# A change to a kernel

A Trainium2 kernel in Tile. Each change is traced through the code before it is run; then its result is given, and at the end why.

## The inputs

From the reference program:

~~~python
kernel_name = 'mk_gnn_preln_d1_gnn_r8_e49cb8'
_drawn_inputs = setup_inputs
def setup_inputs(seed: int=0):
    np.random.seed(seed)
    _w = jnp.asarray
    def _rec_inputs():
        import jax
        import jax.numpy as jnp
        _gk = jax.random.key(seed)
        x = -0.0003713 + 1 * jax.random.normal(jax.random.fold_in(_gk, 1), (6250, 256), jnp.float32)
        src = jax.random.randint(jax.random.fold_in(_gk, 2), (100000,), 0, 6250, jnp.int32)
        dst = jax.random.randint(jax.random.fold_in(_gk, 3), (100000,), 0, 6250, jnp.int32)
        _o = jnp.argsort(dst, stable=True)
        src = src[_o]
        dst = dst[_o]
        return (x, src, dst)
    x, src, dst = _rec_inputs()
    def _L0_gnn_setup():
        import jax, jax.numpy as jnp
        import numpy as np
        N = 6250
        E = 100000
        C = 256
        NOUT = 64
        NL = 4
        def _glorot(key, shape):
            fan_in, fan_out = (shape[-2], shape[-1])
            lim = np.sqrt(6.0 / (fan_in + fan_out)).astype(np.float32)
            return jax.random.uniform(key, shape, jnp.float32, -lim, lim)
        key = jax.random.key(seed)
        ks = jax.random.split(key, 16)
        inp = {'x': jax.random.normal(ks[0], (N, C), jnp.float32), 'src': jax.random.randint(ks[1], (E,), 0, N, jnp.int32), 'dst': jax.random.randint(ks[2], (E,), 0, N, jnp.int32), 'W1s': _glorot(ks[3], (NL - 1, C, C)), 'b1s': jax.random.normal(ks[4], (NL - 1, C), jnp.float32) * 0.01, 'W2s': _glorot(ks[5], (NL - 1, C, C)), 'b2s': jax.random.normal(ks[6], (NL - 1, C), jnp.float32) * 0.01, 'W3s': _glorot(ks[7], (NL - 1, C, C)), 'b3s': jax.random.normal(ks[8], (NL - 1, C), jnp.float32) * 0.01, 'cW1': _glorot(ks[9], (C, C)), 'cb1': jax.random.normal(ks[10], (C,), jnp.float32) * 0.01, 'cW2': _glorot(ks[11], (C, NOUT)), 'cb2': jax.random.normal(ks[12], (NOUT,), jnp.float32) * 0.01, 'cW3': _glorot(ks[13], (NOUT, C)), 'cb3': jax.random.normal(ks[14], (C,), jnp.float32) * 0.01}
        return inp
    _L0_gnn_all = _L0_gnn_setup()
    _L0_gnn_in = {k: v for k, v in _L0_gnn_all.items() if k in ('W1s', 'b1s', 'W2s', 'b2s', 'W3s', 'b3s', 'cW1', 'cb1', 'cW2', 'cb2', 'cW3', 'cb3')}
    del _L0_gnn_all
    return {'x': x, 'src': src, 'dst': dst, 'L0_gnn_W1s': _L0_gnn_in['W1s'], 'L0_gnn_b1s': _L0_gnn_in['b1s'], 'L0_gnn_W2s': _L0_gnn_in['W2s'], 'L0_gnn_b2s': _L0_gnn_in['b2s'], 'L0_gnn_W3s': _L0_gnn_in['W3s'], 'L0_gnn_b3s': _L0_gnn_in['b3s'], 'L0_gnn_cW1': _L0_gnn_in['cW1'], 'L0_gnn_cb1': _L0_gnn_in['cb1'], 'L0_gnn_cW2': _L0_gnn_in['cW2'], 'L0_gnn_cb2': _L0_gnn_in['cb2'], 'L0_gnn_cW3': _L0_gnn_in['cW3'], 'L0_gnn_cb3': _L0_gnn_in['cb3']}
def setup_inputs(seed=0):
    import zlib
    import numpy as np
    out = dict(_drawn_inputs(seed))
    spreads = {}
    factors = {'x': 36.531,
     'L0_gnn_b1s': 64.0,
     'L0_gnn_b2s': 39.015,
     'L0_gnn_b3s': 29.823,
     'L0_gnn_cb1': 200.0,
     'L0_gnn_cb2': 200.0,
     'L0_gnn_cb3': 200.0}
    for name, (base, spread) in spreads.items():
        noise = np.random.default_rng([zlib.crc32(name.encode()), seed]).standard_normal(out[name].shape)
        drawn = base * np.exp(spread * noise) if base else spread * noise
        out[name] = jnp.asarray(drawn.astype(out[name].dtype))
    for name, factor in factors.items():
        out[name] = (out[name] * factor).astype(out[name].dtype)
    return out
~~~

## The kernel

This version passes the check below. Parts that the changes do not touch are left out, as marked.

~~~python
from contextlib import ExitStack
import concourse.bass as bass
import concourse.tile as tile
from concourse import mybir
from concourse.masks import make_identity
from concourse._compat import with_exitstack
F32 = mybir.dt.float32
I32 = mybir.dt.int32
U8 = mybir.dt.uint8
F32R = mybir.dt.float32r
BF16 = mybir.dt.bfloat16
AF = mybir.ActivationFunctionType
OP = mybir.AluOpType
PSUM = bass.MemoryType.PSUM
DRAM = bass.MemoryType.DRAM
P = 128
# ... lines 17 to 36 left out
):
    nc = tc.nc
    N, C = x.shape
    (E,) = src.shape
    NLAYER = W1s.shape[0]
    NOUT = cW2.shape[1]
    EPS = 1e-5
    KC = C // P
    NT = -(-N // P)
    LAST = N - (NT - 1) * P
    EC = -(-E // P)
    NB = NT + 1
# ... lines 49 to 55 left out
    dram = ctx.enter_context(tc.tile_pool(name="dram", bufs=1, space=DRAM))
# ... lines 57 to 73 left out
    def rows_io(ap, t0, n, sb, load):
        whole = n if t0 + n < NT or LAST == P else n - 1
        if whole:
            d = ap[t0 * P:(t0 + whole) * P, :].rearrange("(t p) c -> p t c", p=P)
            s = sb[:, :whole, :]
            nc.sync.dma_start(out=s if load else d, in_=d if load else s)
        if whole < n:
            d = ap[(t0 + whole) * P:N, :]
            s = sb[:LAST, whole, :]
            nc.sync.dma_start(out=s if load else d, in_=d if load else s)
# ... lines 84 to 91 left out
        for t0, n in groups:
# ... lines 93 to 107 left out
    with tc.tile_pool(name="prep", bufs=1) as prep, tc.tile_pool(
        name="norm", bufs=2
    ) as norm, tc.tile_pool(
        name="prep_ps", bufs=2, space=PSUM
    ) as pps, tc.tile_pool(name="prep_ps1", bufs=1, space=PSUM) as pps1:
# ... lines 113 to 142 left out
        ones_row = prep.tile([P, EC], F32, name="ones_row")
        nc.vector.memset(ones_row, 1.0)
        before_i = prep.tile([P, P], I32, name="before_i")
        nc.gpsimd.iota(before_i, pattern=[[1, P]], base=0, channel_multiplier=-1)
        before = prep.tile([P, P], F32, name="before")
        nc.vector.tensor_scalar(before, before_i, 0.0, None, op0=OP.is_gt)
        iota_t = prep.tile([P, NSLOT], F32, name="iota_t")
        nc.gpsimd.iota(iota_t, pattern=[[1, NSLOT]], base=0, channel_multiplier=0,
                       allow_small_or_imprecise_dtypes=True)
        eq = prep.tile([P, NB, EC], U8, name="eq")
        cnt = prep.tile([P, NB], F32, name="cnt")
        for b in range(NB):
            nc.vector.tensor_scalar(eq[:, b, :], hi, float(b), None, op0=OP.is_equal,
# ... lines 156 to 158 left out
        tiles_i = prep.tile([P, NB], I32, name="tiles_i")
        nc.vector.tensor_scalar(tiles_i, tot, float(P - 1), None, op0=OP.add)
        nc.vector.tensor_scalar(tiles_i, tiles_i, 7, None, op0=OP.arith_shift_right)
        tiles = prep.tile([P, NB], F32, name="tiles")
        nc.vector.tensor_copy(tiles, tiles_i)
        ends = prep.tile([P, NB], F32, name="ends")
        nc.vector.tensor_tensor_scan(ends, ones_row[:, :NB], tiles, 0.0, op0=OP.mult, op1=OP.add)
        base = prep.tile([P, NB], F32, name="base")
        nc.vector.tensor_sub(base, ends, tiles)
        nc.vector.tensor_scalar(base, base, float(P), -1.0, op0=OP.mult, op1=OP.add)
        prior = pps1.tile([P, NB], F32, name="prior")
        nc.tensor.matmul(prior, before, cnt, start=True, stop=True)
# ... lines 171 to 173 left out
        tt_i = prep.tile([P, 1], I32, name="tt_i")
        nc.vector.tensor_scalar(tt_i[:NB], tot_t[:NB], float(P - 1), None, op0=OP.add)
        nc.vector.tensor_scalar(tt_i[:NB], tt_i[:NB], 7, None, op0=OP.arith_shift_right)
        tt = prep.tile([P, 1], F32, name="tt")
        nc.vector.tensor_copy(tt[:NB], tt_i[:NB])
        start_t = pps1.tile([P, 1], F32, name="tot_t")
        nc.tensor.matmul(start_t[:NB], before[:NB, :NB], tt[:NB], start=True, stop=True)
        first = prep.tile([P, 1], F32, name="first")
        nc.vector.tensor_copy(first[:NB], start_t[:NB])
        begun = prep.tile([P, NSLOT], F32, name="begun")
        nc.vector.tensor_scalar(begun[:NT], iota_t[:NT], first[:NT, 0:1], None, op0=OP.is_ge)
        for s in range(0, NSLOT, 512):
# ... lines 186 to 188 left out
            nc.vector.tensor_scalar(off[:, s:s + w], row[:, :w], -1.0, float(C),
                                    op0=OP.add, op1=OP.mult)
        rank = prep.tile([P, EC], F32, name="rank")
        nc.vector.memset(rank, 0.0)
        for b in range(NB):
            run = pps.tile([P, EC], F32, name="run")
            nc.vector.tensor_tensor_scan(run, ones_row, eq[:, b, :], base[:, b:b + 1],
                                         op0=OP.mult, op1=OP.add)
            nc.vector.copy_predicated(rank, eq[:, b, :], run)
        slot = prep.tile([P, EC], I32, name="slot")
        nc.vector.tensor_copy(slot, rank)
        lane = prep.tile([P, EC], I32, name="lane")
        nc.vector.tensor_scalar(lane, slot, P - 1, None, op0=OP.bitwise_and)
        nc.vector.tensor_scalar(slot, slot, 7, None, op0=OP.arith_shift_right)
        addr = prep.tile([P, EC], I32, name="addr")
        nc.vector.scalar_tensor_tensor(addr, lane, float(NSLOT), slot, op0=OP.mult, op1=OP.add)
        scatters = []
        for c in range(EC):
# ... lines 207 to 212 left out
            tc.declare_no_dep(st.ins, group="scatter", reason="each edge has a slot of its own")
            tc.add_to_no_dep_group("scatter", st.ins)
            scatters.append(st.ins)
        norm_relu(norm)
        held = prep.tile([P, NSLOT], I32, name="held")
        ld = nc.sync.dma_start(out=held, in_=slots.rearrange("(p t) one -> p (t one)", p=P))
        for st in scatters:
            tc.add_manual_dep(
                ld.ins, st.name,
                mybir.DependencyInfo(mybir.DependencyClass.Sync, mybir.DependencyReason.DATA),
                reason="the scatters don't wait for each other",
            )
        nc.vector.tensor_scalar(idx, held, 7, None, op0=OP.arith_shift_right)
        held_lo = prep.tile([P, NSLOT], I32, name="held_lo")
# ... lines 227 to 247 left out
    for l in range(NLAYER):
        layers.append((
# ... lines 250 to 257 left out
    work = ctx.enter_context(tc.tile_pool(name="work", bufs=2))
    gath = ctx.enter_context(tc.tile_pool(name="gath", bufs=24))
    hots = ctx.enter_context(tc.tile_pool(name="hots", bufs=AHEAD + 4))
    ps_e = ctx.enter_context(tc.tile_pool(name="ps_e", bufs=3, space=PSUM))
    ps_m = ctx.enter_context(tc.tile_pool(name="ps_m", bufs=5, space=PSUM))
    def aggregate(table):
        rows, hot, at = {}, {}, {}
        def ready(j):
            rows[j] = gath.tile([P, C], F32, name="rows")
            nc.gpsimd.indirect_dma_start(
                out=rows[j], out_offset=None, in_=table[:, :],
# ... lines 269 to 272 left out
        with tc.manual_schedule(engines={mybir.EngineType.DVE}):
            for j in range(AHEAD):
                ready(j)
            for j in range(NTILE):
# ... lines 277 to 284 left out
                nc.tensor.matmul(sums, hot.pop(j), rows.pop(j), start=True, stop=True)
# ... lines 286 to 298 left out
    def mlp(weights, mid, table):
        w1, b1, w2, b2, w3, b3 = weights
        for t0, n in groups:
# ... lines 302 to 311 left out
            if table is None:
# ... lines 313 to 316 left out
            for i in range(0, n, 2):
                m = min(2, n - i)
                ps = ps_m.tile([P, 2, C], F32, name="ps")
                for q in range(m):
                    cols = slice((i + q) * P, (i + q + 1) * P)
                    if table is None:
# ... lines 323 to 327 left out
                if table is None:
# ... lines 329 to 332 left out
            if table is None:
                rows_io(out, t0, n, o, False)
            else:
                rows_io(table, t0, n, acc3[:, t0:t0 + n, :], False)
# ... lines 337 to 362 left out
):
    nc = tc.nc
    N, C = x.shape
    (E,) = src.shape
    NLAYER = W1s.shape[0]
    NOUT = cW2.shape[1]
    EPS = 1e-5
    KC = C // P
    NT = -(-N // P)
    LAST = N - (NT - 1) * P
    GD = 4
    NSUB = 2 * NT
    GSUB = 64 // GD
    HW = NT * GD
    STEP = 64
    assert NT <= STEP and STEP * GD <= 256
    W = 512
    AHEAD = 3
    BATCH = 4
    Q = P // 4
    T = 16
# ... lines 384 to 387 left out
    CH = 7
    assert NT % CH == 0
    EB = -(-E // P)
    NEAR = 10 * P
    EC = 892
    FULL = 112
    REST = E - FULL * EC
    assert NSUB < P and 96 <= FULL < P and FULL % 16 == 0 and 0 < REST <= EC - P
# ... lines 396 to 406 left out
    assert sorted(made) == sorted(place_of) and sum(gone[-3]) == panels[0][0] and gone[-2] == panels[-1] and all(n == gone[0][1] for _, n in gone[:-1]) and sorted(
# ... lines 408 to 414 left out
    assert sorted(b for o in over for b in o) == sorted(own) and max(map(len, over)) == 4
# ... lines 416 to 418 left out
    dram = ctx.enter_context(tc.tile_pool(name="dram", bufs=1, space=DRAM))
# ... lines 420 to 426 left out
    idx = const.tile([P, left[NQ]], I32, name="idx")
    late_at = const.tile([P, NO], I32, name="late_at")
    late_ends = const.tile([P, NO, 2], I32, name="late")
# ... lines 430 to 440 left out
    ends_d = dram.tile([1, 2 * (E + P)], I32, name="ends_d")
    w31d = [dram.tile([P, (KC + 1) * C], F32, name=f"w31_{l}") for l in range(NLAYER)]
    mats = [dram.tile([P, NT // CH, n, CH * P], U8, name=f"mat{p}") for p, (_, n) in enumerate(stock)]
    def rows_io(ap, t0, n, sb, load, queue=nc.sync):
        done = []
        whole = n if t0 + n < NT or LAST == P else n - 1
        if whole:
            d = ap[t0 * P:(t0 + whole) * P, :].rearrange("(t p) c -> p t c", p=P)
            s = sb[:, :whole, :]
            done.append(queue.dma_start(out=s if load else d, in_=d if load else s))
        if whole < n:
            for r0, r1 in ((0, LAST // 16 * 16), (LAST // 16 * 16, LAST)):
                d = ap[(t0 + whole) * P + r0:(t0 + whole) * P + r1, :]
                s = sb[r0:r1, whole, :]
                done.append(queue.dma_start(out=s if load else d, in_=d if load else s))
        return done
# ... lines 457 to 461 left out
    def load_biases(pool):
        R = 3 * NLAYER + 2
        rows = pool.tile([R, C], F32, name="brows", bufs=1)
        nc.gpsimd.memset(rows, 0.0)
        r = 0
        for ap in (b1s, cb1, b2s, b3s, cb2):
            n, c = ap.shape if len(ap.shape) == 2 else (1, ap.shape[0])
            nc.sync.dma_start(out=rows[r:r + n, :c], in_=ap if len(ap.shape) == 2
                                else ap.rearrange("(o c) -> o c", o=1))
            if c < P:
                nc.sync.dma_start(out=rows[r:r + n, c:2 * c], in_=ap.rearrange("(o c) -> o c", o=1))
            r += n
        bias = const.tile([P, KC, R], F32, name="bias")
        def turn():
            ps = ps_m.tile([P, W], F32, name="ps")
            for k in range(KC):
                nc.tensor.transpose(ps[:, k * R:(k + 1) * R], rows[:, k * P:(k + 1) * P],
                                    ident[:R, :R])
            return lambda: nc.scalar.copy(bias, ps[:, :KC * R].rearrange("p (k r) -> p k r", k=KC))
        n = NLAYER + 1
        return turn, ([bias[:, :, l] for l in range(n)],
                      [bias[:, :, n + l] for l in range(NLAYER)] + [bias[:, :, R - 1]],
                      [bias[:, :, n + NLAYER + l] for l in range(NLAYER)])
    def fused(pool, w3_aps, w1_aps, turn, b3):
# ... lines 486 to 490 left out
        yield
        def turn_w3(k, box):
# ... lines 493 to 495 left out
            return lambda: nc.scalar.copy(box["w3t"][:, k, :], ps[:, :C])
        def times(i, l, box):
# ... lines 498 to 503 left out
            return lambda: nc.scalar.copy(box["w"][:, i, :], ps[:, :C])
# ... lines 505 to 510 left out
        for l in range(NLAYER):
            box = dict(w3=w3, w1=w1)
            box["w3t"] = pool.tile([P, KC, C], F32, name="w3t", bufs=1)
            yield
            shut()
            open_copies.extend(turn_w3(k, box) for k in range(KC))
            yield
            shut()
            w3 = left_of(l + 1)
            box["w"] = pool.tile([P, KC + 1, C], F32, name="w31", bufs=1)
            open_copies.extend(times(i, l, box) for i in range(KC))
            yield
            shut()
            open_copies.append(times(KC, l, box))
            w1 = right_of(l + 1)
# ... lines 526 to 532 stand in the diff
            tc.add_manual_dep(
                ins.ins, what[0],
                mybir.DependencyInfo(mybir.DependencyClass.Sync,
                                     mybir.DependencyReason.DATA),
                reason=reason,
            )
    def ask(n):
        for _ in range(min(n, len(asks))):
            to, e, at = asks.pop(0)
# ... lines 542 to 545 left out
            after(got, "edges are asked for a few at a time")
    def look(pool):
# ... lines 548 to 551 left out
        assert FR < FP and (EB - FR * FC) % (FP - FR) == 0 and (EB - FR * FC) // (FP - FR) <= FC
        firsts_i = pool.tile([P, FC], I32, name="firsts_i", bufs=1)
        nc.vector.memset(firsts_i, FAR)
        with nc.allow_non_contiguous_dma(reason="each tile's first destination"):
# ... lines 556 to 559 left out
        lows = pool.tile([P, NSUB], F32, name="near", bufs=1)
        nc.gpsimd.iota(lows, pattern=[[64, NSUB]], base=0, channel_multiplier=0,
                       allow_small_or_imprecise_dtypes=True)
        R = FULL + 1
# ... lines 564 to 566 left out
        run = pool.tile([P, EC + 1], I32, name="run", bufs=1)
        srcs = pool.tile([P, EC], I32, name="srcs", bufs=1)
        nc.vector.memset(run[96:], FAR)
        nc.gpsimd.memset(srcs[96:], 0)
        for e, to, m in ((dst, run, EC + 1), (src, srcs, EC)):
            nc.scalar.dma_start(out=to[:FULL, :m], in_=bass.AP(tensor=e.tensor, offset=e.offset,
                                                              ap=[[EC, FULL], [1, m]]))
            nc.scalar.dma_start(out=to[FULL:R, :REST],
                                in_=e[FULL * EC:E].rearrange("(o e) -> o e", o=1))
        yield
        low = pool.tile([P, 1], F32, name="low", bufs=1)
        nc.gpsimd.iota(low, pattern=[[0, 1]], base=0, channel_multiplier=64,
# ... lines 579 to 598 left out
        for c in range(FC):
            nc.tensor.matmul(ps[:NSUB, 0:1], under[:FP, c, :], ones[:FP, 0:1], start=(c == 0),
                             stop=(c == FC - 1))
        def store(to, of, rest):
            of = of.rearrange("p e t -> p (e t)")
            cut = 2 * FULL * EC
            nc.scalar.dma_start(out=to[0:1, :cut].rearrange("o (p x) -> (o p) x", p=FULL),
                                in_=of[:FULL])
# ... lines 607 to 619 stand in the diff
        nc.vector.tensor_scalar(at[:NSUB], at[:NSUB], 0.0, float(E - NEAR), op0=OP.max, op1=OP.min)
        at_i = pool.tile([P, 1], I32, name="at_i", bufs=1)
        nc.vector.tensor_copy(at_i[:NSUB], at[:NSUB])
        near_i = pool.tile([P, NEAR], I32, name="near_i", bufs=1)
        nc.gpsimd.indirect_dma_start(
# ... lines 625 to 630 stand in the diff
        yield
        names = pool.tile([P, NO, 4], F32, name="names", bufs=1)
        nc.gpsimd.memset(names, float(NSUB))
        for k, o in enumerate(over):
            nc.gpsimd.iota(names[:, k, :len(o)], pattern=[[1, len(o)]], base=o[0],
                           channel_multiplier=0, allow_small_or_imprecise_dtypes=True)
        lane = pool.tile([P, 1], F32, name="lane", bufs=1)
        nc.gpsimd.iota(lane, pattern=[[0, 1]], base=0, channel_multiplier=1,
                       allow_small_or_imprecise_dtypes=True)
        place_i = pool.tile([P, NQ, PW], I32, name="hi", bufs=1)
        for q, (b, _) in enumerate(gone):
            nc.gpsimd.iota(place_i[:, q, :], pattern=[[1, PW]], base=T * b, channel_multiplier=0)
        halves = pool.tile([P, 3], I32, name="halves", bufs=1)
        nc.gpsimd.iota(halves[:, 0:1], pattern=[[0, 1]], base=0, channel_multiplier=1)
        nc.vector.tensor_scalar(halves[:, 1:2], halves[:, 0:1], 1, None, op0=OP.arith_shift_right)
# ... lines 646 to 649 left out
        nc.vector.tensor_copy(block, halves[:, 1:2])
        nc.vector.tensor_scalar(since, halves[:, 1:2], float(T), None, op0=OP.mult)
        nc.vector.tensor_scalar(even, halves[:, 2:3], -1.0, 1.0, op0=OP.mult, op1=OP.add)
        for q, (b, _) in enumerate(gone):
            nc.gpsimd.iota(place[:, q:q + 1], pattern=[[0, 1]], base=T * P * b,
                           channel_multiplier=P, allow_small_or_imprecise_dtypes=True)
        node = pool.tile([P, GSUB, NSUB - S0], F32, name="chunk", bufs=1)
        nc.gpsimd.iota(node, pattern=[[STEP * GD, GSUB], [STEP * 64, NSUB - S0]],
# ... lines 658 to 667 stand in the diff
        starts = pool.tile([NSUB, GSUB], I32, name="starts", bufs=1)
        under = junk.rearrange("p (q e) -> p q e", q=GSUB + 1)
        shape = [NSUB, GSUB + 1, NEAR // FINE]
        nc.vector.tensor_tensor(under[:NSUB], near[:NSUB, None, ::FINE].to_broadcast(shape),
                                steps[:NSUB, :, None].to_broadcast(shape), OP.is_lt)
        rough = pool.tile([P, GSUB + 1], F32, name="rough", bufs=1)
        nc.vector.tensor_reduce(rough[:NSUB], under[:NSUB], axis=mybir.AxisListType.X, op=OP.add)
        nc.vector.tensor_scalar(rough[:NSUB], rough[:NSUB], float(FINE), float(-FINE), op0=OP.mult,
# ... lines 676 to 678 left out
        nc.vector.tensor_scalar(starts, rough[:NSUB, :GSUB], float(E - P), 2.0, op0=OP.min,
                                op1=OP.mult)
        parts_of = [(0, 6), (6, 6), (12, 4)]
        assert sum(n for _, n in parts_of) == GSUB
        taken = {}
        def windows(i):
            q0, n = parts_of[i]
            w = taken[i] = pool.tile([P, n, P, 2], F32, name="split", bufs=2)
            for q in range(n):
                asks.append((w[:NSUB, q].rearrange("p e t -> p (e t)"), split_d,
# ... lines 689 to 691 left out
        yield
        for i in range(len(EXACT)):
            nc.scalar.activation(junk2[:NSUB], near[:NSUB], AF.Sign, bias=edge[:NSUB, i:i + 1],
                                 accum_out=less[:NSUB, i:i + 1])
            if i != 1:
                yield
        nc.vector.tensor_scalar(less[:NSUB], less[:NSUB], -0.5, float(NEAR // 2), op0=OP.mult,
                                op1=OP.add)
        nc.vector.tensor_scalar(first[:NSUB], less[:NSUB], at[:NSUB, 0:1], None, op0=OP.add)
        NV = 3 + len(CUTS)
        both = pool.tile([P, NV], F32, name="both", bufs=1)
        sel = pool.tile([P, NQ, PW], F32, name="srcs", bufs=1)
        some = pool.tile([P, NQ, PW], F32, name="junk", bufs=1)
        nc.vector.tensor_scalar(both[:NSUB, 0:1], first[:NSUB, 0:1], even[:NSUB, 0:1], None,
                                op0=OP.mult)
        nc.vector.tensor_scalar(both[:NSUB, 1:2], low[:NSUB], even[:NSUB, 0:1], None, op0=OP.mult)
        nc.vector.tensor_scalar(both[:NSUB, 4:6], less[:NSUB, 1:3], less[:NSUB, 0:1], None,
                                op0=OP.subtract)
        nc.vector.tensor_scalar(both[:NSUB, 2:4], both[:NSUB, 4:6], even[:NSUB, 0:1], None,
                                op0=OP.mult)
        nc.vector.tensor_tensor(more[:NSUB], both[:NSUB, 5:6], both[:NSUB, 4:5], OP.subtract)
        nc.vector.scalar_tensor_tensor(both[:NSUB, 4:5], more[:NSUB], even[:NSUB, 0:1],
                                       both[:NSUB, 4:5], op0=OP.mult, op1=OP.add)
        nc.vector.tensor_scalar(some[:NSUB], place_i[:NSUB], since[:NSUB, 0:1], float(T - 1),
                                op0=OP.subtract, op1=OP.is_le)
        nc.vector.tensor_scalar(sel[:NSUB], place_i[:NSUB], since[:NSUB, 0:1], 0.0,
                                op0=OP.subtract, op1=OP.is_ge)
        nc.vector.tensor_tensor(sel[:NSUB], sel[:NSUB], some[:NSUB], OP.mult)
        begin_size = pool.tile([P, 2, NO, 4], F32, name="begins", bufs=1)
        for i, c in enumerate((0, 5)):
            nc.vector.tensor_scalar(begin_size[:NSUB, i], names[:NSUB], block[:NSUB, 0:1],
                                    both[:NSUB, c:c + 1], op0=OP.is_equal, op1=OP.mult)
        yield
# ... lines 725 to 738 left out
        short = float((T - own[NT - 1]) * P)
        nc.vector.tensor_scalar(begins[:, k, i:i + 1], begins[:, k, i:i + 1], short, None,
                                op0=OP.subtract)
        nc.vector.tensor_scalar(rest[:, k, i:i + 1], rest[:, k, i:i + 1], short, None, op0=OP.add)
        nc.vector.tensor_scalar(rest, rest, float(-T * P), 0.0, op0=OP.add, op1=OP.max)
# ... lines 744 to 748 left out
        nc.vector.tensor_scalar(rest, rest, float(P), None, op0=OP.is_gt)
        nc.vector.tensor_reduce(wrong[:, 5:6], rest, axis=mybir.AxisListType.XY, op=OP.max)
        part = pool.tile([P, NQ], F32, name="part", bufs=1)
        nc.vector.scalar_tensor_tensor(part[:PW], spread[:PW, :, 1], float(-T), spread[:PW, :, 0],
                                       op0=OP.mult, op1=OP.add)
        nc.vector.tensor_tensor(part[:PW], part[:PW], place[:PW], OP.add)
        from_i = pool.tile([P, NQ], I32, name="from_i", bufs=1)
        nc.vector.tensor_scalar(from_i[:PW], part[:PW], float(E), 2.0, op0=OP.min, op1=OP.mult)
        base = pool.tile([P, NQ], F32, name="base", bufs=1)
        nc.vector.tensor_scalar(base[:PW], spread[:PW, :, 1], -1.0, None, op0=OP.add)
        gds = pool.tile([P, NQ, P, 2], I32, name="near_i", bufs=1)
        for q, (_, n) in enumerate(gone):
            asks.append((gds[:n * T, q].rearrange("p e t -> p (e t)"), ends_d,
                         from_i[:n * T, q:q + 1]))
        yield
        def divided(i):
# ... lines 765 to 770 stand in the diff
                    for k in range(m):
                        nc.tensor.transpose(ps[:, k * NSUB:(k + 1) * NSUB],
                                            w[:NSUB, k0 + k, :, j], ident[:NSUB, :NSUB])
                    v = ps[:, :m * NSUB].rearrange("p (q s) -> p q s", q=m)[:, :, S0:]
                    cut = slice(q0 + k0, q0 + k0 + m)
                    if j:
                        nc.scalar.copy(o[:, cut, :], v)
# ... lines 778 to 791 stand in the diff
        nc.vector.tensor_reduce(wrong[:R, 0:1], down[:R], axis=mybir.AxisListType.X, op=OP.max)
        yield
        size = pool.tile([P, GSUB], F32, name="size", bufs=1)
        nc.vector.tensor_tensor(size[:NSUB], rough[:NSUB, 1:], rough[:NSUB, :GSUB], OP.subtract)
        nc.vector.tensor_scalar(size[:NSUB], size[:NSUB], float(P - FINE), None, op0=OP.is_gt)
        nc.vector.tensor_reduce(wrong[:NSUB, 1:2], size[:NSUB], axis=mybir.AxisListType.X,
                                op=OP.max)
        nc.vector.tensor_scalar(wrong[:NSUB, 2:3], less[:NSUB, 2:], float(NEAR), None,
                                op0=OP.is_ge)
        nc.vector.scalar_tensor_tensor(wrong[:NSUB, 2:3], first[:NSUB, 2:], float(E),
                                       wrong[:NSUB, 2:3], op0=OP.is_lt, op1=OP.mult)
        nc.vector.scalar_tensor_tensor(begins, begins, float(T * P), since4, op0=OP.add,
                                       op1=OP.subtract)
        nc.vector.tensor_tensor(rest[:, :, 1:], begins[:, :, 1:], begins[:, :, :3], OP.subtract)
        nc.vector.tensor_copy(rest[:, :, 0], begins[:, :, 0])
        nc.vector.scalar_tensor_tensor(rest, since4, lane[:, 0:1], rest, op0=OP.is_le, op1=OP.mult)
        nc.vector.tensor_reduce(begins[:, :, 0], rest, axis=mybir.AxisListType.X, op=OP.add)
        nc.vector.tensor_scalar(begins[:, :, 0], begins[:, :, 0], lane[:, 0:1], float(E - 1),
                                op0=OP.add, op1=OP.min)
        nc.vector.tensor_scalar(late_at, begins[:, :, 0], 2.0, None, op0=OP.mult)
        off = spread[:, :, 2:2 + len(CUTS)]
        for i, (c0, c1) in enumerate(CUTS):
            nc.vector.tensor_scalar(off[:PW, :, i], off[:PW, :, i],
                                    float((c0 + c1) * P // 2), 2.0 / ((c1 - c0) * P),
                                    op0=OP.subtract, op1=OP.mult)
        nc.vector.tensor_tensor(off[:PW], off[:PW], off[:PW], OP.mult)
        nc.vector.tensor_scalar(off[:PW], off[:PW], 1.0004, None, op0=OP.is_gt)
        for w, (q0, q1) in ((3, (0, NQ - 1)), (4, (NQ - 1, NQ))):
            rows = gone[q0][1] * T
            nc.vector.tensor_reduce(wrong[:rows, w:w + 1], off[:rows, q0:q1, :],
                                    axis=mybir.AxisListType.XY, op=OP.max)
        yield
        ask(len(asks))
        yield
        fd = pool.tile([P, NQ, P], F32, name="run", bufs=1)
        fs = pool.tile([P, NQ, P], F32, name="near", bufs=1)
        for q0, q1 in ((0, NQ - 1), (NQ - 1, NQ)):
            r = gone[q0][1] * T
            nc.vector.tensor_tensor(fd[:r, q0:q1], gds[:r, q0:q1, :, 0],
                                    base[:r, q0:q1, None].to_broadcast([r, q1 - q0, P]),
                                    OP.subtract)
            nc.scalar.copy(fs[:r, q0:q1], gds[:r, q0:q1, :, 1])
        yield
        for t, o in ((fs, idx), (fd, rel)):
# ... lines 836 to 839 left out
            if o is idx:
# ... lines 841 to 848 left out
        pending.append(places)
        yield
# ... lines 851 to 855 left out
        nc.vector.tensor_reduce(amiss, bad[:1, :6], axis=mybir.AxisListType.X, op=OP.add)
        nc.vector.tensor_scalar(good, amiss, 0.0, None, op0=OP.is_equal)
    def normed(pool, ps_t, ps_z):
        G, LEAD = 6, 4
        w1 = load_w("w1_0", W1s[0], pool, nc.scalar, bufs=1)
        each = {}
        rstd = pool.tile([P, NT], F32, name="rstd", bufs=1)
        shift = pool.tile([P, NT], F32, name="shift", bufs=1)
# ... lines 864 to 886 stand in the diff
                both = pool.tile([P, G, 2], F32, name="pair", bufs=2)
                nc.vector.tensor_tensor(apart[:, :m], v[:, :m, 1], v[:, :m, 4], OP.subtract)
                nc.vector.tensor_tensor(both[:, :m, :], v[:, :m, 1:3], v[:, :m, 4:6], OP.add)
                nc.vector.scalar_tensor_tensor(apart[:, :m], apart[:, :m], float(C // 4),
                                               apart[:, :m], op0=OP.mult, op1=OP.mult)
                nc.vector.tensor_tensor(both[:, :m, 1], both[:, :m, 1], apart[:, :m], OP.add)
                std = pool.tile([P, G], F32, name="std", bufs=2)
                nc.scalar.activation(std[:, :m], both[:, :m, 1], AF.Sqrt, bias=eps, scale=1.0 / C)
                stds.append((s, t0, m, std, both))
        def settle(s):
            while stds and stds[0][0] <= s:
                _, t0, m, std, both = stds.pop(0)
                nc.vector.reciprocal(rstd[:, t0:t0 + m], std[:, :m])
                nc.vector.scalar_tensor_tensor(shift[:, t0:t0 + m], both[:, :m, 0], -0.5,
                                               rstd[:, t0:t0 + m], op0=OP.mult, op1=OP.mult)
        def scale(s):
            i0, n = pairs[s]
            h[s] = pool.tile([P, 2, C], F32, name="h", bufs=2)
            for i in range(i0, i0 + n):
                nc.scalar.activation(h[s][:, i - i0, :], xs[i // G * G][:, i % G, :], AF.Relu,
                                     bias=shift[:, i:i + 1], scale=rstd[:, i:i + 1])
        def turn(s):
            n = pairs[s][1]
            hs = h.pop(s)
            pt = ps_t.tile([P, W], F32, name="agg")
# ... lines 912 to 916 left out
            nc.scalar.copy(ht[s][:, :, :n * P],
                           pt.rearrange("p (c n) -> p c n", c=KC)[:, :, :n * P])
        def times(s):
            n = pairs[s][1]
            t = ht.pop(s)
            zp[s] = ps_z.tile([P, W], F32, name="bp")
# ... lines 923 to 926 left out
            paced[:] = [mm.ins.name]
        def out(s):
            i0, n = pairs[s]
# ... lines 930 to 932 left out
            copy = nc.scalar.copy if s % 3 == 1 else nc.vector.tensor_copy
            copy(o, zp.pop(s)[:, :n * C].rearrange("p (i c) -> p i c", c=C))
        def four(s):
            if s % 2 == 0 and s + 1 < len(pairs):
                return None
            i0 = pairs[s - s % 2][0]
            return i0, pairs[s][0] + pairs[s][1] - i0, s - s % 2
        def high(s):
            if four(s):
                i0, n, k = four(s)
                nc.scalar.copy(XY[:, i0:i0 + n, :C], zs[k][:, :n, :])
        def low(s):
            if four(s):
                i0, n, k = four(s)
                nc.vector.tensor_tensor(XY[:, i0:i0 + n, C:], zs[k][:, :n, :],
                                        XY[:, i0:i0 + n, :C].bitcast(F32), OP.subtract)
        def keep(s):
# ... lines 950 to 983 stand in the diff
            turn_biases, (b1, b2, b3) = load_biases(prep)
# ... lines 985 to 999 stand in the diff
                next(rows)
                ask(2)
                if i in STAGES:
                    next(looked, None)
            for _ in rows:
                pass
            for _ in ahead_w:
                pass
            for _ in looked:
                pass
            still = ps_t.tile([P, W], F32, name="agg")
            for _ in range(8):
                nc.tensor.matmul(still, XY[:, 1, :P], XY[:, 0, :], start=True, stop=True)
        work = ctx.enter_context(tc.tile_pool(name="work", bufs=1))
# ... lines 1014 to 1032 left out
        pairs = {}
        def pair(hots, k):
            if k < len(batches):
                s = batches[k][0]
                pairs[s] = hots.tile([P, 2, GSUB, 2], BF16, name="pairs", bufs=3)
                nc.scalar.copy(pairs[s], clT[:, :, :, s - S0, None].to_broadcast([P, 2, GSUB, 2]))
# ... lines 1039 to 1044 left out
        def low_hot(hots, k):
            if k < len(batches):
                s, q0 = batches[k]
                lo = hots.tile([P, BATCH, P], BF16, name="lo", bufs=2)
                one_hot(lo, lanes, pairs[s][:, 1, q0:q0 + BATCH, :], P)
                hot[k] = [lo]
        def high_hot(hots, k):
            if k < len(batches):
                s, q0 = batches[k]
                hi = hots.tile([P, BATCH, HW], BF16, name="hi", bufs=2)
                one_hot(hi, cols, pairs[s][:, 0, q0:q0 + BATCH, :], HW)
                hot[k].append(hi)
        def build(hots, ats, ps_b):
            each = GSUB // BATCH
# ... lines 1059 to 1063 left out
            for k, (s, q0) in enumerate(batches):
# ... lines 1065 to 1068 left out
                if q0 == 0:
                    pair(hots, k + each)
                for q in range(0, BATCH, 2):
# ... lines 1072 to 1080 left out
                    if step % 2 or step <= 2 * PRE:
                        nc.scalar.copy(o, v)
# ... lines 1083 to 1093 left out
                    yield
        CHUNKS = [0, 1, 3, 4, 5, 6, 2]
        assert 4 // panels[0][1] == 1 and sorted(CHUNKS) == [*range(NT // CH)]
# ... lines 1097 to 1110 left out
        def later(n, fn):
            due.append((now[0] + n, fn))
        def job(first, last, fn):
            jobs.append((now[0] + first, now[0] + last, fn))
        queue, lock = [], [0]
        def step(visit):
            g = queue[0]
            rush = any(o["hurry"] for o in queue)
            first, last = g["first"], g["last"]
            if rush:
                first = min(first, g["since"] + 3)
            if now[0] < max(first, free[0]) or not (visit or last <= now[0] or rush):
# ... lines 1123 to 1127 left out
            if g["steps"]:
                g["first"], g["last"] = now[0] + g["far"], now[0] + g["far"] + (0 if g["brisk"] else SPAN)
            else:
                queue.pop(0)
        def tick(layer):
            now[0] += 1
            run = [f for t, f in due if t <= now[0]]
            due[:] = [(t, f) for t, f in due if t > now[0]]
            for f in run:
                f()
            visit = layer.meets()
            for task in list(jobs):
                first, last, fn = task
                if max(first, lock[0]) <= now[0] and (visit or last <= now[0]):
# ... lines 1142 to 1150 left out
        def split(l, j, m, z):
            fresh.update((l + 1, k) for k in range(j, j + m))
            nc.scalar.copy(XY[:, j:j + m, :C], z[:, :m, :])
            later(1, lambda: nc.vector.tensor_tensor(XY[:, j:j + m, C:], z[:, :m, :],
                                                     XY[:, j:j + m, :C].bitcast(F32), OP.subtract))
        def reload(l, j):
            if (l, j) in used and (l, j) in kept and l < NLAYER:
                wanted.append((l, j))
                bring()
        def bring():
            while wanted:
# ... lines 1162 to 1164 left out
                elif late is not None and l == 0 and lent[1] < BACK:
# ... lines 1166 to 1172 left out
                rows_io(tables[l + 1], j, 1, z, True)
                def back(l=l, j=j, z=z, of=of):
                    split(l, j, 1, z)
# ... lines 1176 to 1181 left out
        def bring_inputs(b0, n):
            assert layers[NLAYER].sent == len(layers[NLAYER].order)
            assert layers[NLAYER].done == layers[NLAYER].n
            inputs[b0] = [gath.tile([P, C], F32, name="rows") for _ in range(n)]
            for i, t in enumerate(inputs[b0]):
                rows_io(x, b0 + i, 1, t[:, None, :], True)
# ... lines 1188 to 1191 left out
        def mlp(l, b0, n, h1, hurry, far, brisk=False):
# ... lines 1193 to 1202 left out
            def second(i):
                if i == 0:
                    h2.append(work.tile([P, KC, W], F32, name="h2"))
# ... lines 1206 to 1236 left out
            def ask_inputs():
                for i in range(0, n, 2):
# ... lines 1239 to 1242 left out
                    rows_io(x, b0 + i, m, xt, True)
            def given_out(i, m, ps):
                w3 = weights[l][1]
                if b0 in inputs:
                    xs = inputs[b0][i:i + m]
                else:
                    xt = asked_for[i]
                    xs = [xt[:, :m, :]]
# ... lines 1251 to 1254 left out
                def add():
                    each = m // len(xs)
                    for q, t in enumerate(xs):
                        o = slice(q * each, (q + 1) * each)
                        t = t if each == m else t[:, None, :]
                        nc.vector.tensor_tensor(z[:, o, :], v[:, o, :], t, OP.add)
                later(soon, add)
                later(soon + 1, lambda: rows_io(out, b0 + i, m, z, False,
                                                nc.scalar if b0 in inputs and i else nc.sync))
            def third(i):
# ... lines 1265 to 1284 left out
                def store():
                    rows_io(tables[l + 1], b0 + i, m, z, False)
                    blocks = range(b0 + i, b0 + i + m)
                    kept.update((l, j) for j in blocks)
                    if all((l, j) in used for j in blocks):
                        split(l, b0 + i, m, z)
                    else:
                        for j in blocks:
                            reload(l, j)
                    if sum(1 for k, _ in kept if k == l) == NT:
                        layers[l + 1].begin()
                        later(1, lambda: load_weights(l + 1))
                later(2 * soon - 1, store)
# ... lines 1298 to 1313 left out
            queue.append(dict(steps=[seconds, thirds], since=now[0], first=now[0] + wait,
                              last=now[0] + wait + (0 if hurry or brisk else SPAN),
                              far=2 if hurry else far, hurry=hurry, brisk=brisk))
        class Gathered:
            def __init__(self, l):
                self.l, self.sent, self.done = l, 0, 0
                self.first, self.rest, self.turns = None, 0, []
# ... lines 1321 to 1329 left out
                self.rows, self.us, self.hots = {}, [], -1
                self.order, self.upto, self.shared = [], [0], {}
                seen_over = set()
                for g, rounds in self.visits:
# ... lines 1334 to 1338 left out
                    assert len(used_at) == own[b] + len(new)
                    self.order += [(g, k) for k in sorted(used_at, key=lambda k: (used_at[k], k))]
                    self.upto.append(len(self.order))
            def meets(self):
                if self.first is None or self.done == self.n or now[0] < self.rest:
                    return False
                return now[0] >= ends[self.l] + LATE[self.l] or clock[0] >= self.first + (
                    self.upto[self.done + 1] - self.upto[1]) * self.pace
            def begin(self):
                if self.l:
                    self.one_hots(0)
                else:
                    later(PRE // 2, pending.pop())
# ... lines 1352 to 1355 left out
                self.first = clock[0] + self.lead
            def flow(self):
                if self.first is not None:
                    self.send(int((clock[0] - self.first + self.lead) / self.pace) + 1)
            def send(self, upto):
                while self.sent < min(upto, len(self.order)):
# ... lines 1362 to 1367 left out
                    else:
# ... lines 1369 to 1371 left out
                        t = gath.tile([P, C], F32, name="rows")
                        self.rows[g, k] = t
# ... lines 1374 to 1379 left out
                    after(got, "rows are asked for evenly over a layer")
# ... lines 1381 to 1521 left out
        ends = [sum(1 for k, *_ in units if k <= l) for l in range(NLAYER + 1)]
# ... lines 1523 to 1537 left out
        def passed(t, ins=None):
# ... lines 1539 to 1543 left out
        def prepare(u):
            while ready[0] < min(u, len(units)):
# ... lines 1546 to 1562 left out
                each = CH * (4 // n)
# ... lines 1564 to 1610 left out
        def product_of_team(b0, n, ps_a, beside, hurry):
            us, h1 = [], []
            def turn(i, two):
# ... lines 1614 to 1616 left out
                if not h1:
                    if not hurry:
                        held.add(b0)
                    h1.append(work.tile([P, KC, W], F32, name="h1", bufs=2) if hurry else
# ... lines 1621 to 1690 left out
        with tc.tile_pool(name="hots", bufs=1) as hots, tc.tile_pool(
            name="ats", bufs=1
        ) as ats, tc.tile_pool(name="rings", bufs=AHEAD + 2) as rings, tc.tile_pool(
            name="gath", bufs=22
        ) as gath, tc.tile_pool(
            name="ps_a", bufs=2, space=PSUM
        ) as ps_a, tc.tile_pool(name="ps_b", bufs=3, space=PSUM) as ps_b:
# ... lines 1698 to 1718 left out
        gath = ctx.enter_context(tc.tile_pool(name="gath2", bufs=27))
# ... lines 1720 to 1746 left out
):
# ... lines 1748 to 1752 left out
    done = nc.values_load(good[0:1, 0:1], min_val=0, max_val=1)
# ... lines 1754 to 1759 left out
def kernel(**inputs):
# ... lines 1761 to 1765 left out
    for name in _INS:
        a = _np.ascontiguousarray(inputs[name])
        arrays[f"in_{name}_dram"] = a
        args.append(nc.dram_tensor(f"in_{name}_dram", a.shape, mybir.dt.from_np(a.dtype), kind="ExternalInput").ap())
    shape, dtype = _OUT
    args.append(nc.dram_tensor("out_0_dram", shape, mybir.dt.from_np(_np.dtype(dtype)), kind="ExternalOutput").ap())
# ... lines 1772 to 1775 left out
~~~

## The check

Each version is built for the chip and then run in the instruction-level simulator with its race detector on. The run must end, and the outputs must be finite and agree with the reference within bounds. A version can fail by a data race, a semaphore race, a deadlock, NaN or inf, wrong values, a read of memory that it has not written, or a refusal by the build. The simulator fills memory that was never written with NaN and refuses most reads of bytes that still belong to an earlier tile. Tile gives a tile its slot at its first write; tiles of one tag take their slots in the order in which the code first writes them, while other ready work may be reordered; a deadlock over slots is found when the kernel is built.

## Change 1, to the kernel above

~~~diff
--- before.py
+++ after.py
@@ -526,7 +526,7 @@
             yield
             shut()
             nc.sync.dma_start(out=w31d[l], in_=box["w"].rearrange("p k c -> p (k c)"))
-    paced, asks, awaited, pending = [], [], [], []
+    paced, asks, pending = [], [], []
     def after(ins, reason, what=None):
         what = paced if what is None else what
         if what:
@@ -607,13 +607,6 @@
             nc.scalar.dma_start(out=to[0:1, cut:cut + 2 * rest], in_=of[FULL:R, :2 * rest])
         chunk = pool.tile([P, EC], I32, name="chunk", bufs=1)
         split = pool.tile([P, EC, 2], F32, name="split", bufs=2)
-        ends = pool.tile([P, EC, 2], I32, name="split", bufs=2)
-        nc.scalar.copy(ends[:R, :, 0], run[:R, :EC])
-        nc.scalar.copy(ends[:R, :, 1], srcs[:R])
-        store(ends_d, ends, REST + P)
-        nc.vector.tensor_scalar(chunk[:R], srcs[:R], 7, None, op0=OP.arith_shift_right)
-        nc.vector.scalar_tensor_tensor(split[:R, :, 0], run[:R, :EC], float(STEP), chunk[:R],
-                                       op0=OP.mult, op1=OP.add)
         yield
         at = pool.tile([P, 1], F32, name="at_f", bufs=1)
         nc.vector.tensor_scalar(at[:NSUB], ps[:NSUB, 0:1], -1.0, float(P), op0=OP.add, op1=OP.mult)
@@ -625,6 +618,9 @@
             out=near_i[:NSUB, :], out_offset=None, in_=dst.rearrange("(o e) -> o e", o=1),
             in_offset=bass.IndirectOffsetOnAxis(ap=at_i[:NSUB, 0:1], axis=1),
         )
+        nc.vector.tensor_scalar(chunk[:R], srcs[:R], 7, None, op0=OP.arith_shift_right)
+        nc.vector.scalar_tensor_tensor(split[:R, :, 0], run[:R, :EC], float(STEP), chunk[:R],
+                                       op0=OP.mult, op1=OP.add)
         nc.vector.scalar_tensor_tensor(split[:R, :, 1], chunk[:R], float(-P), srcs[:R],
                                        op0=OP.mult, op1=OP.add)
         store(split_d, split, REST)
@@ -658,10 +654,14 @@
                        base=STEP * 64 * S0, channel_multiplier=0,
                        allow_small_or_imprecise_dtypes=True)
         yield
+        ends = pool.tile([P, EC, 2], I32, name="split", bufs=2)
+        nc.scalar.copy(ends[:R, :, 0], run[:R, :EC])
+        nc.scalar.copy(ends[:R, :, 1], srcs[:R])
+        store(ends_d, ends, REST + P)
+        yield
         near = pool.tile([P, NEAR], F32, name="near", bufs=1)
-        ins = nc.vector.tensor_scalar(near[:NSUB], near_i[:NSUB], low[:NSUB, 0:1], None,
-                                      op0=OP.subtract)
-        awaited.append(ins.ins.name)
+        nc.vector.tensor_scalar(near[:NSUB], near_i[:NSUB], low[:NSUB, 0:1], None,
+                                op0=OP.subtract)
         less = pool.tile([P, 3], F32, name="less", bufs=1)
         junk2 = near_i.bitcast(BF16)[:, :NEAR]
         first = pool.tile([P, 3], F32, name="first", bufs=1)
@@ -765,6 +765,8 @@
             q0, n = parts_of[i]
             w = taken.pop(i)
             for j, o in enumerate((cT, loT)):
+                if j:
+                    yield
                 for k0 in range(0, n, 3):
                     m = min(3, n - k0)
                     ps = ps_m.tile([P, W], F32, name="ps")
@@ -778,14 +780,14 @@
                     else:
                         nc.vector.tensor_tensor(o[:, cut, :], v, node[:, cut, :], OP.subtract)
         ask(len(asks) - NQ - parts_of[1][1])
-        divided(0)
+        yield from divided(0)
         windows(2)
         yield
         ask(len(asks) - NQ - parts_of[2][1])
-        divided(1)
+        yield from divided(1)
         yield
         ask(len(asks))
-        divided(2)
+        yield from divided(2)
         yield
         down = pool.tile([P, EC], BF16, name="junk", bufs=1)
         nc.vector.tensor_tensor(down[:R], run[:R, 1:EC + 1], run[:R, :EC], OP.is_lt)
@@ -864,23 +866,23 @@
         xs, h, ht, zp, zs, stds = {}, {}, {}, {}, {}, []
         assert nc.vector.BN_STATS_DIM == 6 and C % 4 == 0
         pairs = [(i, min(2, NT - i)) for i in range(0, NT, 2)]
-        def load(t0):
-            n = min(G, NT - t0)
-            xs[t0] = pool.tile([P, G, C], F32, name="xs", bufs=4)
+        def load(t0, i0=0, i1=G):
+            n = min(i1, NT - t0)
+            if i0 == 0:
+                xs[t0] = pool.tile([P, G, C], F32, name="xs", bufs=4)
             if t0 + n == NT and LAST < P:
                 nc.gpsimd.memset(xs[t0][:, n - 1, :], 0.0)
-            done = rows_io(x, t0, n, xs[t0], True)
-            if 2 * G <= t0 < 4 * G:
-                for ins in done:
-                    after(ins, "what the first edges need is on its way before", awaited)
+            rows_io(x, t0 + i0, n - i0, xs[t0][:, i0:, :], True)
+        HEAD = 2
+        group_of = {i: 0 if i < HEAD else max(i // G * G, HEAD) for i in range(NT)}
         def moments(s):
             i0, n = pairs[s]
-            t0 = i0 // G * G
+            t0 = group_of[i0]
             if i0 == t0:
                 each[t0] = pool.tile([P, G, 6], F32, name="stats", bufs=2)
             for i in range(i0, i0 + n):
-                nc.vector.bn_stats(each[t0][:, i - t0, :], xs[t0][:, i - t0, :])
-            if (i0 + n) % G == 0 or i0 + n == NT:
+                nc.vector.bn_stats(each[t0][:, i - t0, :], xs[i // G * G][:, i % G, :])
+            if group_of.get(i0 + n) != t0:
                 m = i0 + n - t0
                 v = each.pop(t0)
                 apart = pool.tile([P, G], F32, name="apart", bufs=1)
@@ -950,34 +952,43 @@
             if four(s):
                 i0, n, k = four(s)
                 rows_io(tables[0], i0, n, zs.pop(k), False)
-        for t0 in (0, G):
-            load(t0)
+        load(0, 0, HEAD)
+        yield
+        load(0, HEAD)
+        load(G)
         yield
         moments(0)
         yield
-        for s in range(1, LEAD):
-            moments(s)
-        settle(LEAD - 1)
-        yield
+        settle(0)
+        yield
+        first_moments = ((1, 2), (3, 4), (5, 6))
+        assert [k for ks in first_moments for k in ks] == [*range(1, len(first_moments) + LEAD)]
         for s in range(len(pairs) + 5):
             if s == 1:
                 for t0 in (2 * G, 3 * G):
                     load(t0)
+            if s <= len(first_moments):
+                settle(s + LEAD)
             if s % (G // 2) == 0 and s and s * 2 + 3 * G < NT:
                 load(s * 2 + 3 * G)
             for lag, f in ((3, out), (4, high), (0, scale), (1, turn), (2, times), (-LEAD, moments),
                            (4, low), (5, keep)):
-                if 0 <= s - lag < len(pairs) and (f is not moments or s - lag >= LEAD):
+                if f is moments and s < len(first_moments):
+                    for k in first_moments[s]:
+                        f(k)
+                elif 0 <= s - lag < len(pairs):
                     f(s - lag)
-            settle(s + LEAD - 1)
+            if s >= len(first_moments):
+                settle(s + LEAD - 1)
             yield
     with tc.manual_schedule():
         with tc.tile_pool(name="prep", bufs=2) as prep, tc.tile_pool(
             name="ps_t", bufs=2, space=PSUM
         ) as ps_t, tc.tile_pool(name="ps_z", bufs=2, space=PSUM) as ps_z:
             looked = look(prep)
+            rows = normed(prep, ps_t, ps_z)
+            next(rows)
             next(looked)
-            rows = normed(prep, ps_t, ps_z)
             next(rows)
             make_identity(nc, ident)
             nc.vector.memset(eps, EPS)
@@ -985,15 +996,13 @@
             ahead_w = fused(prep, [W3s[l] for l in range(NLAYER)],
                             [W1s[l + 1] for l in range(NLAYER - 1)] + [cW1], turn_biases, b3)
             next(ahead_w)
+            next(rows)
             next(looked)
             next(rows)
-            next(looked)
             for t, pattern in ((cols, [[1, NT], [STEP, GD]]), (lanes, [[1, P]]), (colf, [[1, P]])):
                 nc.gpsimd.iota(t, pattern=pattern, base=0, channel_multiplier=0,
                                allow_small_or_imprecise_dtypes=True)
-            next(rows)
-            next(looked)
-            STAGES = (1, 2, 3, 4, 5, 9, 13, 15, 16, 17, 18, 20, 21)
+            STAGES = (0, 1, 3, 5, 6, 7, 8, 9, 13, 14, 15, 16, 18, 19, 20, 21, 22, 23, 24)
             for i in range(len(range(0, NT, 2)) + 5):
                 if i >= 1:
                     next(ahead_w, None)
~~~

### Trace

1. The hunks, in order.
   - The `awaited` list goes.
   - In `look`, the `ends` block leaves the second stage. `chunk` and `split[..., 0]` move below the `near_i` gather. `ends` (tag `split`, bufs 2) and its store to `ends_d` become a stage of their own before `near`.
   - The `near` write no longer records its name.
   - `divided` gains a `yield` when `j` is 1, and its three calls become `yield from`.
   - `load` takes `i0, i1`; `group_of` alters the grouping of `stats`, `std`, `pair`.
   - The prologue and first trips of `normed` change.
   - The driver reorders `next(rows)` and `next(looked)`, and `STAGES` goes from 13 to 19 entries.

2. `awaited`. Its printed uses were the append after `near` and the `after(ins, ..., awaited)` in `load`; both go. Did that dependency protect data? It tied loads of `x` into `xs` to the `near` subtraction. These share no tile, so only pacing is lost. `after` keeps its `what` parameter, and `ask` passes none. Lines 542 to 545 are left out, but their last printed line calls `after` with two arguments.

3. Tag `split`, two slots. First writes now come as `split` (third stage), `ends` (fifth), then w0, w1, w2 through the gathers. Slots: split 0, ends 1, w0 0, w1 1, w2 0. w0 waits for the store of `split`, w1 for the store of `ends`; both are issued earlier on the scalar queue. w2 waits for the transposes of w0 in `divided(0)`, and `windows(2)` runs only after `yield from divided(0)` ends. Every wait points backwards in code order, so no cycle appears.

4. Do the sources of the moved `ends` still live? It reads `run[:R, :EC]` and `srcs[:R]`. `run` is also read later by `down`, and the next `run` tile is `fd`, after that. The next `srcs` tile is `sel`, written at least one stage after the new place. Row 112 past REST holds FAR and 0 from the memsets of partitions 96 up, so `REST + P` columns are all written. `chunk` is no input of `ends`; its successor `node` is first written by `iota` in stage four, after both `chunk` readers in stage three.

5. `ends_d`. Its readers are the `gds` gathers, appended to `asks` well after the new store, and the use of `late_at` later still. Tile tracks the `ends_d` tile and puts a wait on the store's completion. The Trainium skill (DMA: Bandwidth & Descriptors) says that same-queue placement would not order a dependent DMA and the completion semaphore does; that semaphore is what this dependency yields.

6. Stage three. `at` is read from `ps`, filled in stage two. `ps` is now held while `settle(0)`, the iotas and `normed` trip 0 are issued. Could a neighbour need its slot? `ahead_w` steps only from `i >= 1`, while stage three runs at `i = 0`; `normed` uses the `ps_t` and `ps_z` pools. The holder is read before another `ps` user is issued. `split[..., 0]` and `split[..., 1]` are both written before `store(split_d, ...)`.

7. `divided` as generator. At the pause j=0 is done: each `ps` was filled by transposes and drained by the subtract. Of this call's `ps` tiles and `w`, only `w` stays alive. The driver's `ask(2)` may run in the pause. Before `divided(0)`, the driver's `ask(2)` has already popped w0, w1 and 4 of the NQ of `gds`, so `asks` holds 3 `gds` entries; `ask(len(asks) - NQ - 6)` pops nothing, and w0 is complete. The pause then pops two `gds` gathers, into the slot of `near_i`. After `windows(2)` the list is 1 of `gds` and 4 of w2; `len - NQ - 4` is negative, and w1 is complete before `divided(1)` through the driver's `ask(2)`. As the count is negative in both calls, `range(min(n, len(asks)))` is empty. w2 is complete before `divided(2)` too: `ask(len(asks))` would pop any rest. A `gds` gather popped early writes the slot of `near_i`, whose last use (`junk2`) was issued before `gds` joined the list. Each call has its `yield from`, so no body is silently skipped.

8. `load`. N = 6250 gives NT = 49, LAST = 106. `load(0, 0, 2)`: n = 2, blocks 0 and 1 go to `xs[0][:, 0:2]`. `load(0, 2)`: n = 6, `rows_io(x, 2, 4, xs[0][:, 2:, :])` fills 2 to 5. `load(6)` defaults to i0 = 0. Last, `load(48)`: n = 1, memset of slice 0, then rows 0-95 and 96-105, in the same tile. The two loads of `xs[0]` meet in no byte.

9. `group_of`: 0,1 to 0; 2..5 to 2; 6..11 to 6; ... 48 to 48. `moments(0)`: m = 2, closes as `group_of.get(2)` is 2. `moments(1)` opens `each[2]`, columns 0,1; `moments(2)` columns 2,3, m = 4. `moments(5)` closes 6..11 with m = 6. `moments(24)`: `get(49)` is None, m = 1. The statistics read `xs[i // G * G][:, i % G]`, matching where the loads put block i.

10. Does `rstd` exist before each `scale`? The prologue settles pair 0. Trip 0: `scale(0)`, then moments 1, 2. Trip 1: `settle(5)` closes 2..5, `scale(1)`, moments 3, 4. Trip 2: `scale(2)` uses 4,5; moments 5, 6, where 6 reads `xs[12]`, loaded in trip 1. Trip 3: `settle(7)` closes 6..11 before `scale(3)`; moments 7. Trip 4: moments 8 closes 12..17. Trip 5: `settle(8)`, after `scale(5)` (10, 11). Trip 6: `scale(6)` uses 12, settled. Trip 7: moments 11 closes 18..23, settled in trip 8, before `scale(9)`. Last: moments 24 comes in trip 20, `settle(24)` in trip 21, `scale(24)` in trip 24. The assertion is [1..6] equal to range(1, 7), true.

11. Slots in `normed`. `xs` has four: 0, 6, 12, 18; 24 is loaded in trip 3, after `scale(2)`, the last reader of `xs[0]`. `std` and `pair` have two and at most two are outstanding: group 6's in trip 2 comes after group 2's settle in trip 1. `stats` similarly: `each[6]` is popped in `moments(5)` before `moments(6)` opens `each[12]`.

12. Driver. Rows are stepped four times before the loop: load head, load rest, `moments(0)`, `settle(0)`; then 30 trips for 30 yields, so trip i is s = i. `eps` is memset before the third step, which issues the Sqrt that reads it. `looked` gets 2 steps before and 19 inside; four new yields against 4 + 13 before give 21. Any remainder is drained by `for _ in looked`. `make_identity` precedes every transpose of `divided`.

13. New operands: the moved instructions keep their engines, start partitions and dtypes, and nothing on GpSimd touches PSUM. No tile grows, so no space sum is owed.

14. The riskiest new access is the gather of w2 into slot 0 while `divided` is split by yields; `windows(2)` standing after `yield from divided(0)` closes it. The next is `scale(3)` reading `rstd` for block 6, closed by `settle(s + LEAD)` at s = 3. No fault was met on the printed lines; the left-out lines leave a small remainder. The forecast is a pass.

Verdict before the run: it passes the check (chance of passing: 88 in 100).

### Result

The version passed the check.

## Why change 1 passed

A near version read memory that it had not written, or went out of bounds:

~~~text
RuntimeError: Attempt to read data for sbuf tensor shift_118 (id: 23) accessed memory that's uninitialized
~~~

From that version to this one:

~~~diff
--- before.py
+++ after.py
@@ -968,5 +968,5 @@
                 for t0 in (2 * G, 3 * G):
                     load(t0)
-            if s < len(first_moments):
+            if s <= len(first_moments):
                 settle(s + LEAD)
             if s % (G // 2) == 0 and s and s * 2 + 3 * G < NT:
~~~

The place most easily broken is the hand-over between the two settling schedules in `normed`. The rule comes from the code: `scale(s)` reads `shift[:, i:i + 1]` as bias and `rstd[:, i:i + 1]` as scale, and only `settle` writes either.

Group 6..11 closes in `moments(5)`, which `first_moments[2] = (5, 6)` puts in trip 2. That comes after trip 2's own `settle(6)`, so its entry still waits in `stds` when trip 3 starts. Trip 3 runs `scale(3)` on blocks 6 and 7. The line `if s <= len(first_moments):` with `len(first_moments)` equal to 3 still calls `settle(7)` there, ahead of the lag loop, so columns 6 to 11 are written first.

The near version had `if s < len(first_moments):`. Its trip 3 had only the trailing `settle(s + LEAD - 1)`, that is `settle(6)`, after `scale(3)`. The activation then read `shift` columns that nothing had written, as the message says of `shift_118`; the message does not name the instruction, so `scale(3)` is the likely reader, found from the lines that differ.

From trip 4 the trailing call is enough: group 12..17 closes in trip 4, is settled in trip 5 and is first scaled in trip 6.

On a chip. No chip run of this version is shown, and a pass in the simulator leaves that open.

The trace in hindsight. Step 10 decided it: it placed moments 5, which by step 9 closes 6..11, in trip 2 and `settle(7)` ahead of `scale(3)`, which is the hand-over that the near version missed. Its wording that `settle(5)` and `settle(7)` close their groups is loose: `moments(2)` and `moments(5)` close them, and the `settle` calls write their `rstd` and `shift` columns. Step 14 named that read second, behind the w2 gather.

Step 6 is false where it says "`ahead_w` steps only from `i >= 1`": the driver also calls `next(ahead_w)` once before the loop, ahead of stage two, so `ps` is not yet filled and the finding stands.

Steps 2 and 7 rested partly on left-out lines, the rest of `ask` and the tail of `windows`. The result settles for the simulator the open doubts over the `split` slots and the pauses in `divided`.

To carry over. When a loop's first trips follow a schedule of their own, list for the first trip after them which groups are closed but not yet settled, and check that a settling call stands before that trip's reader.
